# A change to a kernel

A Trainium2 kernel in raw Bass. Each change is traced through the code before it is run; then its result is given, and at the end why.

## The inputs

The reference program's inputs, by name, type and shape:

~~~text
x: float32 [2, 256, 128]
ctx_1024: float32 [2, 512, 128]
mask_BxS2_ff1: float32 [2, 512]
mask_SxS2_bk0: bool [256, 512]
mask_BxS2_ik1: int32 [2, 512]
L0_xattn_w_q: float32 [16, 128, 64]
L0_xattn_w_k: float32 [16, 128, 64]
L0_xattn_w_v: float32 [16, 128, 64]
L0_xattn_w_o: float32 [1024, 128]
L0_xattn_b_o: float32 [128]
L0_ffn_tile_sigs: float32 [8, 128]
L0_ffn_W: float32 [8, 128, 128]
L0_ffn_b: float32 [8, 128]
L1_xattn_Wq: float32 [128, 128]
L1_xattn_Wk: float32 [128, 128]
L1_xattn_Wv: float32 [128, 128]
L1_xattn_Wo: float32 [128, 128]
L1_ffn_Wq: float32 [128, 128]
L1_ffn_bq: float32 [128]
L1_ffn_Wk: float32 [128, 128]
L1_ffn_bk: float32 [128]
L1_ffn_Wv: float32 [128, 128]
L1_ffn_bv: float32 [128]
L1_ffn_Wo: float32 [128, 128]
L1_ffn_bo: float32 [128]
L1_ffn_ln1_g: float32 [128]
L1_ffn_ln1_b: float32 [128]
L1_ffn_ln2_g: float32 [128]
L1_ffn_ln2_b: float32 [128]
L1_ffn_gate_w: float32 [128, 8]
L1_ffn_gate_b: float32 [8]
L1_ffn_W1: float32 [8, 128, 512]
L1_ffn_b1: float32 [8, 512]
L1_ffn_W2: float32 [8, 512, 128]
L1_ffn_b2: float32 [8, 128]
L2_xattn_ln_gamma: float32 [128]
L2_xattn_ln_beta: float32 [128]
L2_xattn_w_q: float32 [128, 1024]
L2_xattn_w_kv: float32 [128, 2048]
L2_xattn_w_out: float32 [1024, 128]
L2_xattn_b_out: float32 [128]
L2_xattn_gate: float32 [1]
L2_ffn_weight: float32 [128, 128]
L2_ffn_bias: float32 [128]
L2_ffn_delta_w: float32 [128, 4]
L2_ffn_delta_act: float32 [1]
L3_xattn_Wq: float32 [128, 128]
L3_xattn_bq: float32 [128]
L3_xattn_Wk: float32 [128, 128]
L3_xattn_bk: float32 [128]
L3_xattn_Wv: float32 [128, 128]
L3_xattn_bv: float32 [128]
L3_ffn_attention_mask: float32 [4, 1, 512, 512]
L3_ffn_position_ids: int32 [4, 512]
L3_ffn_router_w: float32 [128, 1]
L3_ffn_router_b: float32 [1]
L3_ffn_wq: float32 [128, 128]
L3_ffn_wk: float32 [128, 128]
L3_ffn_wv: float32 [128, 128]
L3_ffn_wo: float32 [128, 128]
L3_ffn_w1: float32 [128, 512]
L3_ffn_w2: float32 [512, 128]
L3_ffn_ln1: float32 [128]
L3_ffn_ln2: float32 [128]
~~~

## The kernel

This version passes the check below. Parts that the changes do not touch are left out, as marked.

~~~python
from contextlib import ExitStack
import concourse.bass as bass
from concourse import mybir
F32 = mybir.dt.float32
F16 = mybir.dt.float16
BF16 = mybir.dt.bfloat16
I32 = mybir.dt.int32
U8 = mybir.dt.uint8
ALU = mybir.AluOpType
ACT = mybir.ActivationFunctionType
AX = mybir.AxisListType
P = 128
B, S, D = 2, 256, 128
SK = 512
NT = B * S // P
NC = B * SK // P
TOK = B * S
CTX = B * SK
H = 16
DH = 64
DN = 8
INNER = H * DH
NPAIR = INNER // P
# ... lines 24 to 29 left out
BIG = 3.0e38
LAYER_NORMS = ["L0x", "L0f", "L1x", "L1f", "L1fn", "L1gn", "L2a", "L2b", "L2fa", "L3x", "L3f"]
PARTS = ((0, 0), (1, 0), (0, 1))
SLOTS = 32
NSEL = int(0.125 * S) - 1
GS = B * SLOTS
# ... lines 36 to 38 left out
HPI = 2
UPH = B * 2
UPI = HPI * UPH
AHEAD = 3
class Attention:
    def __init__(self, name, heads, keys, dv, project=False, mask=None, scale=1.0):
        self.name, self.heads, self.keys, self.dv = name, heads, keys, dv
        self.project = project
        self.mask, self.scale = mask, scale
        self.kt = keys // P
# ... lines 49 to 58 stand in the diff
        ("L1_ffn_ln1_g", 1), ("L1_ffn_ln1_b", 1), ("L1_ffn_ln2_g", 1), ("L1_ffn_ln2_b", 1),
# ... lines 60 to 72 left out
def build(nc, A, out):
    with ExitStack() as ctx:
        def sb(name, shape, dt=F32):
            return ctx.enter_context(nc.sbuf_tensor(name, shape, dt))
        named = {}
        def sem(name):
# ... lines 79 to 86 stand in the diff
        at = {}
        def take(pe, name, b, times=1):
            at[name] = (b, fills[b])
            if fills[b]:
                pe.wait_ge(free[b], fills[b])
            fills[b] += times
            return bank[b]
        def filled(eng, name, n=0):
            b, k = at[name]
            eng.wait_ge(full[b], k + 1 + n)
            return bank[b]
        def emptied(eng, name, n=0):
            b, k = at[name]
            eng.wait_ge(free[b], k + 1 + n)
        def free_of(name):
            return free[at[name][0]]
        X = sb("X", [P, NT, D])
        ident = sb("ident", [P, P])
# ... lines 105 to 107 left out
        short = sb("short", [P, NSHORT])
# ... lines 109 to 115 stand in the diff
        bigw = sb("bigw", [P, 4, INNER])
        Amat = sb("Amat", [P, H, D])
        V = sb("V", [P, NC, INNER])
        O = sb("Oall", [P, NT, INNER])
        row_b = V[:, 6, :]
        VNH = ctxTm[:].bitcast(F16)[:, 0:CTX].rearrange("p (k d) -> p k d", k=NC)
        VNL = ctxTm[:].bitcast(F16)[:, CTX:2 * CTX].rearrange("p (k d) -> p k d", k=NC)
# ... lines 123 to 128 left out
        p3 = Amat[:, 0:4, :].rearrange("p a c -> p (a c)").rearrange("p (k j) -> p k j", j=GS)
# ... lines 130 to 137 stand in the diff
        VL = V[:, 4:8, :].rearrange("p a c -> p (a c)").bitcast(F16).rearrange("p (k c) -> p k c", k=NC)
        scores_m = sb("scores_m", [P, 4, SK])
        Sm = [scores_m[:, k, :] for k in range(4)]
# ... lines 141 to 151 left out
        rZ = sb("rZ", [P, 2, UPH])
# ... lines 153 to 156 left out
        XN = [sb(f"XN{k}", [P, NT, D]) for k in range(2)]
        XT = [sb(f"XT{k}", [P, TOK]) for k in range(2)]
        X16 = XT[1][:].bitcast(F16).rearrange("p (h t) -> p h t", h=2)
        tmp = sb("tmp", [P, NT, D])
        y_sb = sb("y_sb", [P, NT, D])
        acc = sb("acc", [P, NT, D])
# ... lines 163 to 171 left out
        W2 = [sb(f"W2_{k}", [P, NF, D]) for k in range(2)]
# ... lines 173 to 179 stand in the diff
        q_e = sb("q_e", [P, 16])
# ... lines 181 to 216 left out
        rb = sb("rb", [GS, 2 * H, DN])
# ... lines 218 to 224 stand in the diff
        h3 = sb("h3", [P, NF, GS])
# ... lines 226 to 231 left out
        P32 = [t[:].rearrange("p t d -> p (t d)") for t in (acc, y_sb)]
# ... lines 233 to 238 stand in the diff
        sc8 = sb("sc8", [P, NT, E])
        pr8 = sb("pr8", [P, NT, E])
        g88 = tmp[:, 0:2, :].rearrange("p a (t e j) -> p (a t) e j", e=E, j=E)
        h88 = tmp[:, 2:4, :].rearrange("p a (t e j) -> p (a t) e j", e=E, j=E)
# ... lines 243 to 248 stand in the diff
        for name, n in SHORT:
# ... lines 250 to 253 left out
        def wide(t):
            return t.unsqueeze(1).broadcast_to([P, NT, D])
        def heads(g):
# ... lines 257 to 319 left out
            def scores(i, j):
                u4 = i * (UPI // 4) + j // 4
                hh, b, q = j // 4, (j // 2) % 2, j % 2
                if j % 4 == 0:
                    if a.project:
                        emptied(pe, f"{n}.proj", i * HPI + hh)
                    else:
                        pe.wait_ge(sem(f"{n}.qst"), i * HPI + hh + 1)
                reuse(f"{n}.S{j % 4}", u4)
                for k, (qpart, kpart) in enumerate(PARTS):
                    q0 = qpart * TOK + b * S + q * P
                    k0 = kpart * CTX + b * a.keys
                    mm = pe.matmul(bank[f"S{j % 4}"][:, 0:a.keys], Qst[hh % 2][:, q0:q0 + P],
                                   KT[:, k0:k0 + a.keys], start=(k == 0), stop=(k == 2))
                mm.then_inc(full[f"S{j % 4}"], 1)
# ... lines 335 to 384 left out
        def run(eng, a, rounds):
# ... lines 386 to 389 left out
            rounds(0, True, False)
# ... lines 391 to 396 stand in the diff
                for c in range(chunks + 1):
# ... lines 398 to 405 left out
                    if c:
                        emptied(pe, f"{n}.oT{c - 1}")
                        for t in range(NT):
                            mm = pe.matmul(y[t][:, 0:P], OT[:, c - 1, t * P:(t + 1) * P], W(c - 1),
                                           start=(c == 1), stop=(c == chunks))
                            if c == chunks:
                                mm.then_inc(full[f"S{t}"], 1)
                return
            for c in range(chunks):
# ... lines 415 to 423 stand in the diff
            ps = take(pe, f"{n}.y", "M")
# ... lines 425 to 427 left out
            mm.then_inc(full["M"], 1)
# ... lines 429 to 444 left out
            pe_tiles(pe, f"{name}.b", "O", lambda t: ohT[:, t * P:(t + 1) * P], lambda t: rows8[:], D)
        def pe_l1x_kv(pe):
            pe.wait_ge(sem("ld.L1x"), 4 * 16)
            ps = take(pe, "L1x.wT", "T0")
            for k in range(4):
                mm = pe.transpose(ps[:, k * P:(k + 1) * P], sq[:, k, :], ident[:])
# ... lines 451 to 456 stand in the diff
            pe.transpose(ps[:, 0:NV], vec[:], ident[0:NV, 0:NV]).then_inc(full["O"], 1)
            pe.wait_ge(sem("L0f.sign"), 1)
            ps = take(pe, "L0f.sigT", "O")
            pe.transpose(ps[:, 0:E], signs[:, 1, :], ident[0:E, 0:E]).then_inc(full["O"], 1)
# ... lines 461 to 463 left out
            pe_tiles(pe, "L0f.sc", "M", lambda t: XT[1][:, t * P:(t + 1) * P], lambda t: signT[:], E)
            pe.wait_ge(sem("ld.L0f"), 3 * 16)
            for n in range(2 * NT):
# ... lines 467 to 472 left out
                pe.matmul(ps[:], XT[1][:, t * P:(t + 1) * P],
                          route_w[:, 4 * half:4 * half + 4, :].rearrange("p e d -> p (e d)"),
                          start=True, stop=True).then_inc(full[f"S{n % 4}"], 1)
        def pe_l1x(pe):
            pe.wait_ge(sem("L3f.posf"), 1)
            ps = take(pe, "L3f.pos", "O")
            pe.transpose(ps[:, 0:NT], pos_f[:], ident[0:NT, 0:NT]).then_inc(full["O"], 1)
            pe_wide_values(pe, "L2", range(0, 2), "T0 T1")
# ... lines 481 to 487 stand in the diff
            for g in range(2):
                pe_one(pe, f"{name}.k{g}", f"S{g}", wk, ctxT[:, g * 512:(g + 1) * 512])
            for g in range(2):
# ... lines 491 to 494 left out
                mm.then_inc(full[f"S{2 + g}"], 1)
        def pe_l1f(pe):
            pe_ln(pe, "L1f", XN[1])
            emptied(pe, "L1f.xt")
            pe.wait_ge(sem("ld.L1f"), 4 * 16)
# ... lines 500 to 506 stand in the diff
            emptied(pe, "L1g.xt")
            pe.wait_ge(sem("ld.moe"), 2 * 16)
            pe_tiles(pe, "L1f.gate", "M", lambda t: XT[0][:, t * P:(t + 1) * P], lambda t: gate_w[:], E)
# ... lines 510 to 571 left out
            pe_tiles(pe, "L2f.y", "M", lambda t: XT[0][:, t * P:(t + 1) * P], lambda t: sqT[:, 4, :], D)
# ... lines 573 to 660 left out
            pe_tiles(pe, "L3f.sc", "M", lambda t: pickT[:, t * P:(t + 1) * P], lambda t: o3[:], D)
        @block.tensor
        def _(pe):
            pe.wait_ge(sem("ident"), 2)
# ... lines 665 to 687 left out
        def act_copy(act, name, dst, n=512):
            ps = filled(act, name)
            nc.scalar.copy(dst, ps[:, 0:n]).then_inc(free_of(name), 1)
        def act_high(act, name, dst, bias=None, scale=1.0):
            ps = filled(act, name)
            src = ps[:] if len(dst.shape) == 2 else ps[:].rearrange("p (k d) -> p k d", d=dst.shape[-1])
            if bias is None:
                ins = nc.scalar.mul(dst, src, scale)
            else:
                ins = nc.scalar.activation(dst, src, ACT.Identity, bias=bias)
            ins.then_inc(sem(f"high_{at[name][0]}"), 1)
            highs[name] = high_count[at[name][0]] = high_count.get(at[name][0], 0) + 1
        def act_wide_prep(act, L):
            for g in range(4):
                dst = wqT if g // 2 == 0 else wkT
# ... lines 703 to 710 left out
        def act_attention(act, a, last_mask=None):
            n = a.name
            def evac(i, j):
                ps = filled(act, f"{n}.T{j % 2}", affine(i, j, UPI, 2))
                if a.shared and j % 2:
                    if not isinstance(i, int) or i * UPI + j >= 4:
                        act.wait_ge(sem(f"{n}.split"), affine(i, j, UPI, 2) - 1)
                    nc.scalar.copy(P32[j // 2 % 2], ps[:]).then_inc(free[f"T{j % 2}"], 1)
# ... lines 719 to 728 stand in the diff
                if j % UPH == 0 and (not isinstance(i, int) or i * HPI + j // UPH >= 2):
# ... lines 730 to 736 stand in the diff
                filled(act, f"{n}.proj", h)
# ... lines 738 to 740 left out
                nc.scalar.mul(Qst[hh % 2][:, 0:TOK], bank["M"][:], a.scale).then_inc(sem(f"{n}.qhigh"), 1)
# ... lines 742 to 748 left out
            if a.project:
                proj(0, 0)
# ... lines 751 to 756 stand in the diff
        def act_context_kv(act, name, bias=None):
            for g in range(2):
# ... lines 759 to 765 stand in the diff
            def gelus(i, k2):
# ... lines 767 to 785 left out
        def _(act):
# ... lines 787 to 790 left out
            act_attention(act, L0X)
# ... lines 792 to 797 stand in the diff
            act.wait_ge(sem("ld.short"), 16 * len(SHORT))
            nc.scalar.activation(tanh_g[:], shortp["L2_xattn_gate"], ACT.Tanh).then_inc(sem("L2x.tanh"), 1)
            act.wait_ge(sem("L2f.delta"), 1)
            nc.scalar.activation(dexp[:], dlt[:], ACT.Tanh, scale=4.0).then_inc(sem("L2f.tanh"), 1)
            act.wait_ge(sem("L2f.tanh"), 1)
            nc.scalar.activation(dlt[:], dexp[:], ACT.Exp, scale=0.5 * LN2).then_inc(sem("L2f.dexp"), 1)
# ... lines 804 to 817 stand in the diff
            act_moe(act)
# ... lines 819 to 836 left out
        def _(dve):
            chain, told = [0], [0]
            def link(ins):
                chain[0] += 1
                ins.then_inc(sem("dve_chain"), 1)
                dve.wait_ge(sem("dve_chain"), chain[0])
# ... lines 843 to 845 left out
            def ln(name, src, dst, meanwhile=()):
                for t in range(NT):
                    ins = dve.bn_stats(ln_st[:, t, :], src[:, t, :])
                link(ins)
                for t in range(NT):
                    ins = dve.bn_aggr(ln_mv[:, t, :], ln_st[:, t, :])
                link(ins)
                dve.tensor_scalar(ln_ve[:], ln_mv[:, :, 1], EPS, None, ALU.add).then_inc(sem("ln.var"), 1)
                for step in meanwhile:
                    step()
                dve.wait_ge(sem("ln.rstd"), LAYER_NORMS.index(name) + 1)
                for t in range(NT):
                    dve.tensor_scalar(dst[:, t, :], src[:, t, :], ln_mv[:, t, 0:1], ln_rs[:, t:t + 1],
                                      ALU.subtract, ALU.mult).then_inc(sem(f"{name}.xn"), 1)
            def copy(name, dst, n=512):
                ps = filled(dve, name)
                dve.tensor_copy(dst, ps[:, 0:n]).then_inc(free_of(name), 1)
            def low(name, dst, high, bias=None, scale=None):
                ps = filled(dve, name)
                dve.wait_ge(sem(f"high_{at[name][0]}"), highs[name])
                src = ps[:] if len(dst.shape) == 2 else ps[:].rearrange("p (k d) -> p k d", d=dst.shape[-1])
                if bias is not None:
                    ins = dve.scalar_tensor_tensor(out=dst, in0=src, scalar=bias, in1=high, op0=ALU.add,
                                                   op1=ALU.subtract)
                elif scale is not None:
                    ins = dve.scalar_tensor_tensor(out=dst, in0=src, scalar=scale, in1=high, op0=ALU.mult,
                                                   op1=ALU.subtract)
                else:
                    ins = dve.tensor_tensor(dst, src, high, ALU.subtract)
                ins.then_inc(free_of(name), 1)
            def halves(high, rest, src):
                link(dve.tensor_copy(high, src))
                return dve.tensor_tensor(rest, src, high, ALU.subtract)
# ... lines 879 to 883 left out
            def mask_prep():
                dve.wait_ge(sem("ld.mask_in"), 16)
                for q in range(2):
# ... lines 887 to 897 stand in the diff
                    ps = filled(dve, f"{n}.S{j % 4}", affine(i, j, UPI, 4))
                    if a.mask and (not isinstance(i, int) or i * UPI + j >= 4):
                        dve.wait_ge(sem(f"{n}.exp"), i * UPI + j - 3)
                    mxc, nmc = mx[:, j % 4:j % 4 + 1], nm[:, j % 4:j % 4 + 1]
                    k = f"{n}.stat"
                    if a.mask is None:
                        dve.tensor_reduce(nmc, ps[:, 0:a.keys], AX.X, ALU.max, negate=True)\
                            .then_inc(sem(f"{n}.max"), 1)
                        return
                    if a.mask == "zero":
                        dve.wait_ge(sem(f"{n}.zeros"), i * UPI + j + 1)
                        add = zero_m[j % 2]
# ... lines 910 to 919 stand in the diff
                        negate(i, j)
# ... lines 921 to 924 left out
                def negate(i, j):
                    mxc, nmc = mx[:, j % 4:j % 4 + 1], nm[:, j % 4:j % 4 + 1]
                    emptied(dve, f"{n}.S{j % 4}", affine(i, j, UPI, 4))
                    dve.tensor_scalar(nmc, mxc, -2.0, 0.5, ALU.mult, ALU.mult).then_inc(sem(f"{n}.max"), 1)
                def evac(i, j):
                    ps = bank[f"T{j % 2}"]
                    dve.wait_ge(sem(f"{n}.high"), (affine(i, j, UPI, 2) if a.shared else i * UPI + j) + 1)
                    dve.tensor_tensor(PTL[j % 4][:, 0:a.keys], ps[:, 0:a.keys], PTH[j % 4][:, 0:a.keys],
                                      ALU.subtract).then_inc(free[f"T{j % 2}"], 1)
                def proj(h, hh):
                    dve.wait_ge(sem(f"{n}.qhigh"), h + 1)
                    dve.scalar_tensor_tensor(out=Qst[hh % 2][:, TOK:2 * TOK], in0=bank["M"][:], scalar=a.scale,
                                             in1=Qst[hh % 2][:, 0:TOK], op0=ALU.mult, op1=ALU.subtract)\
                        .then_inc(free["M"], 1)
# ... lines 939 to 954 stand in the diff
                                      rZ[:, hh % 2, :].unsqueeze(2).broadcast_to([P, UPH, a.dv]), ALU.mult)\
                        .then_inc(free["O"], 1)
# ... lines 957 to 988 left out
                nr = a.units // UPI
# ... lines 990 to 995 stand in the diff
                    for step in between[k:k + 1]:
# ... lines 997 to 1004 left out
            def choose(src, count):
# ... lines 1006 to 1010 left out
                link(dve.tensor_tensor(h88, h88, before[:].unsqueeze(1).broadcast_to([P, NT, E, E]), ALU.mult))
# ... lines 1012 to 1022 stand in the diff
                dve.tensor_copy(dlt[:, 4:8], shortp["L2_ffn_delta_act"].broadcast_to([P, 4]))
# ... lines 1024 to 1032 stand in the diff
                emptied(dve, "L0f.sc")
                choose(sc8, 1)
                tell(sem("L0f.factors"))
                done = [0] * NT
                for pair in range(0, 2 * NT, 2):
                    if pair == NT:
                        copy_rows("L0f.cT")
                    for k in range(4):
                        for n in (pair, pair + 1):
# ... lines 1042 to 1048 left out
                            ins = dve.scalar_tensor_tensor(out=X[:, t, :], in0=bank[f"S{t}"][:, k * P:(k + 1) * P],
# ... lines 1050 to 1063 left out
            def copy_rows(name):
                ps = filled(dve, name)
                dve.tensor_copy(ohT[:], ps[0:E, :]).then_inc(free_of(name), 1)
            def l1x():
                ln("L1x", X, XN[0], lows("L2", range(0, 1)))
                wide_low("L2", 1)
# ... lines 1070 to 1076 stand in the diff
                    dve.wait_ge(sem("moe.hhigh"), NF * (2 * i + k2) + k + 1)
# ... lines 1078 to 1085 left out
            def l1f():
# ... lines 1087 to 1091 left out
                link(dve.tensor_scalar(Zt[:], ps[:], colp["L1_ffn_bq"], float(DN) ** -0.5, ALU.add, ALU.mult))
# ... lines 1093 to 1103 stand in the diff
                                  ALU.add).then_inc(free_of("L1f.y"), 1)
# ... lines 1105 to 1267 left out
            def rms(src, gain, k):
# ... lines 1269 to 1271 left out
                    .then_inc(sem("L3f.ms"), 1)
# ... lines 1273 to 1278 stand in the diff
                link(dve.memset(block_m[:], -1.0e30))
                for r in range(2):
                    dve.memset(par[r * GS:(r + 1) * GS, r:r + 1], 1.0)
                    for b in range(B):
                        p0 = r * GS + b * SLOTS
                        ins = dve.memset(block_m[p0:p0 + SLOTS, b * SLOTS:b * SLOTS + NSEL], 0.0)
                for k in range(4):
                    ins = dve.memset(inv[:, k:k + 1], 10000.0 ** (-k / 4.0))
# ... lines 1287 to 1422 left out
            dve.wait_ge(sem("ld.mask"), 16)
# ... lines 1424 to 1429 stand in the diff
            out_copies(L0X, NPAIR)
# ... lines 1431 to 1444 left out
            tell(sem("done"))
        @block.gpsimd
        def _(pool):
# ... lines 1448 to 1450 left out
            def stage_A(a, L):
# ... lines 1452 to 1456 left out
                def stage(i, k):
                    filled(pool, f"{n}.proj", i * HPI + k)
                    pool.tensor_copy(Ast[k][:], Amat[:, bass.ds(i * HPI + k + 2, 1), :].rearrange("p a d -> p (a d)"))\
                        .then_inc(sem(f"{n}.ast"), 1)
# ... lines 1461 to 1468 left out
                def rounds(i, first, last):
                    for j in range(1, UPI, 2):
                        if j % 4 == 1 and not last:
                            stage(i, j // 4)
# ... lines 1473 to 1491 stand in the diff
                               pattern=[[-1, P]], channel_multiplier=1).then_inc(sem("ident"), 1)
            pool.wait_ge(sem("half"), 1)
            rstd("L0x")
            pool.memset(heads_of[:], float(DN) ** -0.5).then_inc(sem("consts"), 1)
# ... lines 1496 to 1499 left out
                               pattern=[[-DN, H]], channel_multiplier=1).then_inc(sem("pconst"), 1)
# ... lines 1501 to 1504 left out
            pool.wait_ge(sem("pconst"), 1)
            pool.affine_select(out=heads_of[:], in_=heads_of[:], compare_op=ALU.is_ge, fill=0.0, base=DN - 1,
                               pattern=[[DN, H]], channel_multiplier=-1).then_inc(sem("pconst"), 1)
            pool.iota(slot_i[:], [[1, SLOTS]], base=0, channel_multiplier=0).then_inc(sem("pconst"), 1)
            pool.wait_ge(sem("pconst"), 3)
            pool.tensor_copy(slot_f[:], slot_i[:]).then_inc(sem("pconst"), 1)
            pool.wait_ge(sem("pconst"), 4)
# ... lines 1512 to 1514 left out
            pool.memset(s_half[:], -0.5).then_inc(sem("pconst"), 1)
            pool.wait_ge(sem("pconst"), 5)
# ... lines 1517 to 1526 stand in the diff
                if not first:
                    filled(pool, f"moe.y{k2}", i - 1)
                src = W2[k2][:].rearrange("p k d -> p (k d)")
# ... lines 1530 to 1634 left out
            sp.wait_ge(sem("done"), 1)
# ... lines 1636 to 1660 left out
~~~

## The check

Each version is built for the chip and then run in the instruction-level simulator with its race detector on. The run must end, and the outputs must be finite and agree with the reference within bounds. A version can fail by a data race, a semaphore race, a deadlock, NaN or inf, wrong values, a read of memory that it has not written, or a refusal by the build. The simulator fills memory that was never written with NaN and refuses most reads of bytes that still belong to an earlier tile. The race detector takes semaphore waits and drains, with what follows from them, as order. Queue order serves between TensorE's matmuls and transposes, except in the row-tile case below; on another engine it does not order a compute instruction's write after an earlier compute instruction's read, whatever the distance. It also counts as data races, when nothing orders them, two engines on one PSUM bank and 32-partition quadrant, reads included; two matmuls from different row tiles of one tiling mode into one bank and quadrant; and two Pool instructions in which different Q7 cores both read or both write the same 16 partitions, the cores being counted from each operand's start partition. A wait on an engine's compute instruction covers its earlier compute instructions. Most reads of SBUF or PSUM bytes last written under another tensor's name are refused, padding included.

## Change 1, to the kernel above

~~~diff
--- before.py
+++ after.py
@@ -49,10 +49,22 @@
         self.shared = mask == "zero"
         self.units = heads * UPH
 L0X = Attention("L0x", H, SK, DH, project=True, mask="zero", scale=1.0 / DH)
-L1X = Attention("L1x", H, SK, DN, mask="full")
-L1F = Attention("L1f", H, S, DN)
 L2X = Attention("L2x", H, SK, DH, project=True, scale=DH ** -0.5)
 L3X = Attention("L3x", 1, SK, D, mask="row")
+class Packed:
+    def __init__(self, name, keys, mask=False):
+        self.name, self.keys, self.mask = name, keys, mask
+        self.kt = keys // P
+        self.spi = self.kt
+        self.slots = NG * B * self.spi
+        self.lead = self.spi + 2
+HG = 4
+NG = H // HG
+HR = P // HG
+VR = DN + 1
+MSCALE = 64.0
+L1X = Packed("L1x", SK, mask=True)
+L1F = Packed("L1f", S)
 def affine(i, j, per, div):
     return i * (per // div) + j // div
 ROWS = [("L0_xattn_b_o", 1), ("L0_ffn_b", E), ("L1_ffn_bv", 1), ("L1_ffn_bo", 1),
@@ -79,8 +91,10 @@
             if name not in named:
                 named[name] = ctx.enter_context(nc.semaphore(name.replace(".", "_")))
             return named[name]
-        bank = {b: ctx.enter_context(nc.psum_tensor(f"ps{b}", [P, 512], F32))
-                for b in ["S0", "S1", "S2", "S3", "T0", "T1", "O", "M"]}
+        bank = {b: ctx.enter_context(nc.psum_tensor(f"ps{b}", [P, 512], F32))[:] for b in ["S0", "S1", "O", "M"]}
+        pairs = [ctx.enter_context(nc.psum_tensor(f"pspair{k}", [P, 2, 512], F32)) for k in range(2)]
+        for k, b in enumerate(["S2", "S3", "T0", "T1"]):
+            bank[b] = pairs[k // 2][:, k % 2, :]
         full = {b: sem(f"full_{b}") for b in bank}
         free = {b: sem(f"free_{b}") for b in bank}
         fills = {b: 0 for b in bank}
@@ -109,7 +123,9 @@
         one = sb("one", [P, 1])
         minus_half = sb("minus_half", [P, NT])
         heads_of = sb("heads_of", [P, H])
-        heads_one = sb("heads_one", [P, H])
+        ident16 = sb("ident16", [P, P], F16)
+        identb = sb("identb", [P, P], BF16)
+        key_one = sb("key_one", [P, HG + 1])
         before = sb("before", [P, E, E])
         ctxT = sb("ctxT", [P, CTX])
         ctxTm = sb("ctxTm", [P, CTX])
@@ -130,8 +146,9 @@
         p3T = Amat[0:GS, 8:16, :]
         Ast = [sb(f"Ast{k}", [P, D]) for k in range(2)]
         Qst = [sb(f"Qst{k}", [P, 2 * TOK], F16) for k in range(2)]
-        Pb = [sb(f"Pb{k}", [P, SK]) for k in range(4)]
-        PT = [sb(f"PT{k}", [P, SK]) for k in range(4)]
+        PP = sb("PP", [P, 8, SK])
+        Pb = [PP[:, k, :] for k in range(4)]
+        PT = [PP[:, 4 + k, :] for k in range(4)]
         PTH = [PT[k][:].bitcast(F16)[:, 0:SK] for k in range(4)]
         PTL = [PT[k][:].bitcast(F16)[:, SK:2 * SK] for k in range(4)]
         VH = V[:, 0:4, :].rearrange("p a c -> p (a c)").bitcast(F16).rearrange("p (k c) -> p k c", k=NC)
@@ -173,7 +190,6 @@
         mask_in = sb("mask_in", [P, 2, SK], U8)
         mask_b = sb("mask_b", [P, 2, SK])
         mask_n = sb("mask_n", [P, 2, SK], BF16)
-        any_key = sb("any_key", [P, 2])
         mask_i = sb("mask_i", [P, CTX], I32)
         tanh_g = sb("tanh_g", [P, 1])
         q_am = sb("q_am", [P, 16])
@@ -218,7 +234,7 @@
         qkT = sb("qkT", [P, 2, GS])
         mx3 = sb("mx3", [P, H // 2])
         rz3 = sb("rz3", [P, H // 2, 2])
-        o3p = sb("o3p", [P, D])
+        o3p = Amat[:, 5, :]
         o3 = sb("o3", [GS, D])
         o3T = sb("o3T", [P, GS])
         x1 = sb("x1", [GS, D])
@@ -233,6 +249,16 @@
         KN = kT1[:].bitcast(F16)
         q16 = qT1[:].bitcast(F16)
         route_w = Amat[:, 0:E, :]
+        Qaug = [Qst[g // 2][:, (g % 2) * TOK:(g % 2 + 1) * TOK] for g in range(NG)]
+        Kaug = scores_m[:].rearrange("p a c -> p (a c)").bitcast(F16).rearrange("p (g c) -> p g c", g=NG)
+        Qm = [Ast[k][:].bitcast(F16) for k in range(2)]
+        ON = O[:, 0, 0:NT * D].rearrange("p (t d) -> p t d", t=NT)
+        Vaug = O[:, 1:3, :].rearrange("p a c -> p (a c)")[:, 0:NC * H * VR].rearrange("p (k h d) -> p k h d", k=NC, h=H)
+        RSEL = O[:, 3, :].bitcast(F16).rearrange("p (s h x) -> p s h x", s=4, h=H)
+        m16 = Amat[:, 8:10, :].rearrange("p a c -> p (a c)").bitcast(F16).rearrange("p (k q c) -> p k q c", k=2, q=2)
+        maskT = Amat[:, 10:14, :].rearrange("p a c -> p (a c)").bitcast(BF16).rearrange("p (k q) -> p k q", k=SK // P)
+        PX = [PP[:, 2 * k:2 * k + 2, :] for k in range(4)]
+        Osb = tmp[:].rearrange("p t d -> p (t d)")
         OTN = PT[0][:]
         wrow = PT[0][:].rearrange("p (t j) -> p t j", t=NT)
         pickT = PT[1][0:GS, :]
@@ -243,6 +269,9 @@
         rk8 = sb("rk8", [P, NT, E])
         oh8 = sb("oh8", [P, NT, E])
         small = sb("small", [P, 64])
+        nmx = sb("nmx", [P, 2, 8])
+        mq = sb("mq", [P, 8])
+        zq = sb("zq", [P, NT, HG])
         rowp = {n: rows[:, ROW_AT[n], :] for n, _ in ROWS}
         colp = {n: cols[:, E * NF + k:E * NF + k + 1] for k, n in enumerate(COLS)}
         shortp, k0 = {}, 0
@@ -391,6 +420,122 @@
             with eng.Fori(1, nr - 1) as i:
                 rounds(i, False, False)
             rounds(nr - 1, False, True)
+        turns = ["S0", "S1", "M"]
+        turn_of = {}
+        def ring(pe, a, name):
+            k = turn_of[a.name] = turn_of.get(a.name, -1) + 1
+            return take(pe, name, turns[k % 3]), full[turns[k % 3]]
+        def selector(s, g):
+            return RSEL[:, s, HG * g:HG * g + HG, :].rearrange("p j x -> p (j x)")
+        def pe_packed(pe, a, last_v):
+            n, kt, spi = a.name, a.kt, a.spi
+            KX = Kaug[:, :, 0:B * a.keys]
+            def repeat_q(g, ps, done):
+                for k in range(2):
+                    mm = pe.matmul(ps[:], selector(k, g), q16[:, k * TOK:(k + 1) * TOK], start=(k == 0), stop=(k == 1))
+                mm.then_inc(done, 1)
+            def repeat_k(g, c, ps, done):
+                for k in range(2):
+                    mm = pe.matmul(ps[:], selector(2 + k, g), KN[:, k * CTX + c * 512:k * CTX + (c + 1) * 512],
+                                   start=(k == 0), stop=(k == 1))
+                mm.then_inc(done, 1)
+            def natural(ns):
+                it, s = divmod(ns, spi)
+                g, b = divmod(it, B)
+                if s == 0 and b == 0:
+                    emptied(pe, f"{n}.RQ{g}")
+                    for c in range(B * a.keys // 512):
+                        emptied(pe, f"{n}.RK{g}.{c}")
+                for w in (2 * s, 2 * s + 1):
+                    ps, done = ring(pe, a, f"{n}.N{it}.{w}")
+                    j = w % HG
+                    r = slice(HR * j, HR * j + 3 * DN)
+                    for k, qt in enumerate((w // HG,) if kt == 4 else (0, 1)):
+                        mm = pe.matmul(ps[:, k * a.keys:(k + 1) * a.keys],
+                                       Qaug[g][r, b * S + qt * P:b * S + (qt + 1) * P],
+                                       KX[r, g, b * a.keys:(b + 1) * a.keys], start=True, stop=True)
+                    mm.then_inc(done, 1)
+            def turn_max(it):
+                ps, done = ring(pe, a, f"{n}.mT{it}")
+                pe.wait_ge(sem(f"{n}.m16"), it + 1)
+                for q in range(2):
+                    mm = pe.transpose(ps.bitcast(F16)[:, q * P:(q + 1) * P], m16[:, it % 2, q, :], ident16[:])
+                mm.then_inc(done, 1)
+            def scores(k):
+                it, s = divmod(k, spi)
+                g, b = divmod(it, B)
+                c, hp = divmod(s, 2)
+                if k >= 2:
+                    pe.wait_ge(sem(f"{n}.exp"), k - 1)
+                dst = pairs[k % 2]
+                if a.mask:
+                    for hh in range(2):
+                        pe.matmul(dst[:, hh, :], ident16[:], maskT[:, 2 * c:2 * c + 2, :].rearrange("p k q -> p (k q)"),
+                                  start=True, stop=False)
+                if s == 0:
+                    emptied(pe, f"{n}.mT{it}")
+                for cc in range(2):
+                    for hh in range(2):
+                        j = 2 * hp + hh
+                        r = slice(HR * j, HR * j + 3 * DN + 2)
+                        key = b * a.keys + (2 * c + cc) * P
+                        mm = pe.matmul(dst[:, hh, cc * S:(cc + 1) * S], KX[r, g, key:key + P], Qm[it % 2][r, :],
+                                       start=not a.mask, stop=(not a.mask or cc == 1))
+                mm.then_inc(sem(f"{n}.st"), 1)
+            def values(k):
+                it, s = divmod(k, spi)
+                g, b = divmod(it, B)
+                c = s // 2
+                pe.wait_ge(sem(f"{n}.exp"), k + 2)
+                if g and b == 0 and c == 0:
+                    pe.wait_ge(sem(f"{n}.out"), g)
+                for cc in range(2):
+                    kc = 2 * c + cc
+                    for j in range(HG):
+                        mm = pe.matmul(bank["O"][HR * j:HR * j + VR, b * S:(b + 1) * S], Vaug[:, b * kt + kc, HG * g + j, :],
+                                       PX[(k + j // 2) % 4][:, j % 2, cc * S:(cc + 1) * S],
+                                       start=(kc == 0), stop=(kc == kt - 1))
+                mm.then_inc(sem(f"{n}.pv"), 1)
+            def turn_out(g):
+                ps, done = ring(pe, a, f"{n}.ot{g}")
+                pe.wait_ge(sem(f"{n}.out"), g + 1)
+                for t in range(NT):
+                    mm = pe.transpose(ps[:, t * P:(t + 1) * P], Osb[:, t * P:(t + 1) * P], ident[:])
+                mm.then_inc(done, 1)
+            halves = B * a.keys // 512
+            pe.wait_ge(sem(f"{n}.keys"), 1)
+            pe.wait_ge(sem("sel"), 5)
+            ps = take(pe, f"{n}.RQ0", "S2")
+            repeat_q(0, ps, full["S2"])
+            for c in range(halves):
+                ps = take(pe, f"{n}.RK0.{c}", ("S3", "T0")[c])
+                repeat_k(0, c, ps, full[("S3", "T0")[c]])
+            for b in ("S2", "S3", "T0", "T1", "O"):
+                if fills[b]:
+                    pe.wait_ge(free[b], fills[b])
+            for k in range(-a.lead, a.slots + 2):
+                if (k + 1) % spi == 0 and 0 <= (k + 1) // spi < NG * B:
+                    turn_max((k + 1) // spi)
+                if 0 <= k < a.slots:
+                    scores(k)
+                if k + a.lead < a.slots:
+                    natural(k + a.lead)
+                if k == 1:
+                    for v in last_v:
+                        emptied(pe, v)
+                if k >= 2 and k % 2 == 0:
+                    values(k - 2)
+                g, r = divmod(k + a.lead + 4, B * spi)
+                if 1 <= g < NG:
+                    if r == 0:
+                        ps, done = ring(pe, a, f"{n}.RQ{g}")
+                        repeat_q(g, ps, done)
+                    elif r <= halves:
+                        ps, done = ring(pe, a, f"{n}.RK{g}.{r - 1}")
+                        repeat_k(g, r - 1, ps, done)
+                g, r = divmod(k - 1, B * spi)
+                if r == 0 and 1 <= g <= NG:
+                    turn_out(g - 1)
         def pe_out(pe, a, W, chunks):
             n = a.name
             if chunks > 1:
@@ -415,9 +560,9 @@
                 b = f"T{c % 2}"
                 ps = take(pe, f"{n}.oT{c}", b)
                 if c == 0:
-                    emptied(pe, f"{n}.O", a.heads - 1)
+                    emptied(pe, f"{n}.ot{NG - 1}")
                 for t in range(NT):
-                    mm = pe.transpose(ps[:, t * P:(t + 1) * P], O[:, t, c * P:(c + 1) * P], ident[:])
+                    mm = pe.transpose(ps[:, t * P:(t + 1) * P], ON[:, t, :], ident[:])
                 mm.then_inc(full[b], 1)
             for c in range(chunks):
                 emptied(pe, f"{n}.oT{c}")
@@ -451,6 +596,13 @@
             mm.then_inc(full["T0"], 1)
             emptied(pe, "L1x.wT")
             pe_context_kv(pe, "L1x", sqT[:, 1, :], sqT[:, 2, :])
+            ps = take(pe, "L1x.mask", "T1")
+            pe.wait_ge(sem("mask"), 1)
+            for k in range(SK // P):
+                for q in range(2):
+                    mm = pe.transpose(ps.bitcast(BF16)[:, (2 * k + q) * P:(2 * k + q + 1) * P],
+                                      mask_n[:, q, k * P:(k + 1) * P], identb[:])
+            mm.then_inc(full["T1"], 1)
         def pe_l0f(pe):
             pe.wait_ge(sem("ld.vec"), 16 * (1 + len(COLS)))
             ps = take(pe, "vec", "O")
@@ -481,7 +633,7 @@
             pe_ln(pe, "L1x", XN[0])
             emptied(pe, "L1x.xt")
             pe_one(pe, "L1x.q", "M", sqT[:, 0, :], XT[0][:])
-            pe_attention(pe, L1X, KN, XT[0], ["L1x.v0", "L1x.v1"])
+            pe_packed(pe, L1X, ["L1x.v0", "L1x.v1"])
             pe_out(pe, L1X, lambda c: sqT[:, 3, :], 1)
             pe_wide_values(pe, "L2", range(2, 6))
         def pe_context_kv(pe, name, wk, wv):
@@ -500,7 +652,7 @@
             pe_one(pe, "L1f.q", "M", sq[:, 4, :], XT[1][:])
             pe_one(pe, "L1f.k", "S0", sq[:, 5, :], XT[1][:])
             pe_tiles(pe, "L1f.v", "S1", lambda t: XT[1][:, t * P:(t + 1) * P], lambda t: sq[:, 6, :], D)
-            pe_attention(pe, L1F, KN, XT[1], ["L1f.v"])
+            pe_packed(pe, L1F, ["L1f.v"])
             pe_out(pe, L1F, lambda c: sq[:, 7, :], 1)
             pe_wide_values(pe, "L2", range(6, 8), "T0 T1")
             pe_ln(pe, "L1g", XN[0])
@@ -719,10 +871,7 @@
                     return
                 nc.scalar.copy(PTH[j % 4][:, 0:a.keys], ps[:, 0:a.keys]).then_inc(sem(f"{n}.high"), 1)
             def exps(i, j):
-                if a.mask == "full":
-                    emptied(act, f"{n}.S{j % 4}", affine(i, j, UPI, 4))
-                else:
-                    act.wait_ge(sem(f"{n}.max"), i * UPI + j + 1)
+                act.wait_ge(sem(f"{n}.max"), i * UPI + j + 1)
                 if not isinstance(i, int) or i * UPI + j >= 4:
                     b, base = at[f"{n}.T{j % 2}"]
                     act.wait_ge(full[b], base + affine(i, j - 4, UPI, 2) + 1)
@@ -730,7 +879,6 @@
                     emptied(act, f"{n}.O", i * HPI + j // UPH - 2)
                 src = Sm[j % 4] if a.mask else bank[f"S{j % 4}"]
                 nc.scalar.activation(Pb[j % 4][:, 0:a.keys], src[:, 0:a.keys], ACT.Exp, bias=nm[:, j % 4:j % 4 + 1],
-                                     scale=-1.0 if a.mask == "full" else 1.0,
                                      accum_out=Z[:, j % (2 * UPH):j % (2 * UPH) + 1])\
                     .then_inc(sem(f"{n}.exp") if a.mask else free[f"S{j % 4}"], 1)
             def proj(h, hh):
@@ -751,6 +899,40 @@
                 proj(1, 1)
             exps(0, 0)
             run(act, a, rounds)
+        def act_packed(act, a):
+            n, spi = a.name, a.spi
+            KX = Kaug[:, :, 0:B * a.keys]
+            halves = B * a.keys // 512
+            def repeated_q(g):
+                act_copy(act, f"{n}.RQ{g}", Qaug[g])
+            def repeated_k(g, c):
+                ps = filled(act, f"{n}.RK{g}.{c}")
+                nc.scalar.activation(KX[:, g, c * 512:(c + 1) * 512], ps[:], ACT.Identity, bias=key_one[:, HG:HG + 1])\
+                    .then_inc(free_of(f"{n}.RK{g}.{c}"), 1)
+            def exps(k):
+                act.wait_ge(sem(f"{n}.st"), k + 1)
+                if k >= 4:
+                    act.wait_ge(sem(f"{n}.pv"), (k - 4) // 2 + 1)
+                nc.scalar.activation(PX[k % 4], pairs[k % 2][:], ACT.Exp).then_inc(sem(f"{n}.exp"), 1)
+            act.wait_ge(sem("keyone"), 1)
+            repeated_q(0)
+            for c in range(halves):
+                repeated_k(0, c)
+            for k in range(-a.lead, a.slots + 2):
+                if 0 <= k < a.slots:
+                    exps(k)
+                g, r = divmod(k + a.lead + 4, B * spi)
+                if 1 <= g < NG:
+                    if r == 0:
+                        repeated_q(g)
+                    elif r <= halves:
+                        repeated_k(g, r - 1)
+                g, r = divmod(k, B * spi)
+                if r == 0 and 1 <= g <= NG:
+                    act.wait_ge(sem(f"{n}.pv"), g * B * spi // 2)
+                    if g > 1:
+                        filled(act, f"{n}.ot{g - 2}")
+                    nc.scalar.copy(Osb, bank["O"][:]).then_inc(sem(f"{n}.out"), 1)
         def act_out(act, a, chunks):
             for c in range(0, chunks, 2):
                 act_copy(act, f"{a.name}.oT{c}", OT[:, c, :] if chunks > 1 else OTN)
@@ -759,7 +941,9 @@
                 act_high(act, f"{name}.k{g}", KN[:, g * 512:(g + 1) * 512], bias)
             if name == "L1x":
                 for g in range(2):
-                    act_high(act, f"{name}.v{g}", VNH[:, 4 * g:4 * g + 4, :])
+                    ps = filled(act, f"{name}.v{g}")
+                    nc.scalar.copy(Vaug[:, 4 * g:4 * g + 4, :, 0:DN].rearrange("p k h d -> p (k h) d"),
+                                   ps[:].rearrange("p (k d) -> p k d", d=DN)).then_inc(free_of(f"{name}.v{g}"), 1)
         def act_moe(act):
             act.wait_ge(sem("moe.centred"), 1)
             nc.scalar.activation(pr8[:], sc8[:], ACT.Exp).then_inc(sem("moe.exp"), 1)
@@ -792,6 +976,9 @@
             act_out(act, L0X, NPAIR)
             act_copy(act, "L1x.wT", sqT[:, 0:4, :].rearrange("p k d -> p (k d)"))
             act_context_kv(act, "L1x")
+            ps = filled(act, "L1x.mask")
+            act.wait_ge(sem("L0x.ast"), H)
+            nc.scalar.copy(maskT.rearrange("p k q -> p (k q)"), ps.bitcast(BF16)).then_inc(free_of("L1x.mask"), 1)
             act.wait_ge(sem("ld.L0f"), 3 * 16)
             nc.scalar.sign(signs[:, 1, :], signs[:, 0, :]).then_inc(sem("L0f.sign"), 1)
             act_copy(act, "L0f.xt", XT[1][:])
@@ -804,14 +991,14 @@
             act_wide_values(act, "L2", range(0, 2))
             act_copy(act, "L1x.xt", XT[0][:])
             act_high(act, "L1x.q", q16[:, 0:TOK], scale=float(DN) ** -0.5)
-            act_attention(act, L1X)
+            act_packed(act, L1X)
             act_out(act, L1X, 1)
             act_wide_values(act, "L2", range(2, 6))
             act.wait_ge(sem("L3f.angle"), 1)
             nc.scalar.activation(xw[:, :, D + 1:NXW], ang[:], ACT.Sin).then_inc(sem("L3f.trig"), 1)
             act_copy(act, "L1f.xt", XT[1][:])
             act_high(act, "L1f.k", KN[:, 0:TOK], colp["L1_ffn_bk"])
-            act_attention(act, L1F)
+            act_packed(act, L1F)
             act_out(act, L1F, 1)
             act_wide_values(act, "L2", range(6, 8))
             act_copy(act, "L1g.xt", XT[0][:])
@@ -887,11 +1074,9 @@
                     ins = dve.tensor_copy(P32[q], mask_in[:, q, :])
                 link(ins)
                 for q in range(2):
-                    dve.tensor_reduce(any_key[:, q:q + 1], P32[q], AX.X, ALU.max)
                     ins = dve.tensor_scalar(mask_n[:, q, :], P32[q], 0.0, -1.0e9, ALU.is_equal, ALU.mult)
-                link(ins)
-                dve.wait_ge(sem("pconst"), 5)
-                dve.tensor_scalar(heads_one[:], heads_of[:], 0.0, None, ALU.is_gt).then_inc(sem("heads"), 1)
+                ins.then_inc(sem("mask"), 1)
+                dve.wait_ge(sem("mask"), 1)
             def attention(a, bias=None):
                 n = a.name
                 def stat(i, j):
@@ -910,10 +1095,6 @@
                     else:
                         add = bias(j)
                     dve.memset(small[:, 56 + j % 4:57 + j % 4], 0.0)
-                    if a.mask == "full":
-                        dve.tensor_tensor_reduce(Sm[j % 4][:, 0:a.keys], ps[:, 0:a.keys], add, -1.0, BIG, ALU.add,
-                                                 ALU.min, nmc).then_inc(free[f"S{j % 4}"], 1)
-                        return
                     dve.tensor_tensor_reduce(Sm[j % 4][:, 0:a.keys], ps[:, 0:a.keys], add, 1.0, -BIG, ALU.add,
                                              ALU.max, mxc).then_inc(free[f"S{j % 4}"], 1)
                     if a.mask != "zero":
@@ -939,16 +1120,9 @@
                 def recip(i, hh):
                     k = hh % 2
                     dve.reciprocal(rZ[:, k, :], Z[:, k * UPH:(k + 1) * UPH]).then_inc(sem(f"{n}.rz"), 1)
-                    if a.mask == "full":
-                        dve.wait_ge(sem(f"{n}.rz"), 2 * (i * HPI + hh) + 1)
-                        dve.tensor_tensor(rZ[:, k, :].rearrange("p (b q) -> p b q", b=B),
-                                          rZ[:, k, :].rearrange("p (b q) -> p b q", b=B),
-                                          any_key[:].unsqueeze(1).broadcast_to([P, B, 2]), ALU.mult)\
-                            .then_inc(sem(f"{n}.rz"), 1)
                 def norm(i, hh):
                     ps = filled(dve, f"{n}.O", i * HPI + hh)
-                    each = 2 if a.mask == "full" else 1
-                    dve.wait_ge(sem(f"{n}.rz"), each * (i * HPI + hh + 1))
+                    dve.wait_ge(sem(f"{n}.rz"), i * HPI + hh + 1)
                     col = (i * HPI + hh) * a.dv
                     dve.tensor_tensor(O[:, :, bass.ds(col, a.dv)],
                                       ps[:, 0:UPH * a.dv].rearrange("p (t v) -> p t v", t=UPH),
@@ -990,6 +1164,59 @@
                 head = (nr - 1, HPI - 1) if nr else (0, 0)
                 recip(*head)
                 norm(*head)
+            def packed(a):
+                n, spi, kt = a.name, a.spi, a.kt
+                def stat(ns, k):
+                    it, s = divmod(ns, spi)
+                    w = 2 * s + k
+                    ps = filled(dve, f"{n}.N{it}.{w}")
+                    if not a.mask:
+                        dve.tensor_reduce(nmx[:, it % 2, 2 * w:2 * w + 2], ps[:].rearrange("p (q c) -> p q c", q=2), AX.X,
+                                          ALU.max, negate=True).then_inc(free_of(f"{n}.N{it}.{w}"), 1)
+                        return
+                    if ns:
+                        emptied(dve, f"{n}.N{(ns - 1) // spi}.{2 * ((ns - 1) % spi) + k}")
+                    dve.tensor_tensor_reduce(P32[w % 2], ps[:], mask_n[:, w // HG, :], -1.0, BIG, ALU.add, ALU.min,
+                                             nmx[:, it % 2, w:w + 1]).then_inc(free_of(f"{n}.N{it}.{w}"), 1)
+                def spread(it):
+                    emptied(dve, f"{n}.N{it}.{2 * spi - 1}")
+                    link(dve.tensor_scalar(mq[:], nmx[:, it % 2, :], 1.0 / MSCALE, 60000.0, ALU.mult, ALU.min))
+                    src = mq[:].rearrange("p (q j) -> p q j" if kt == 4 else "p (j q) -> p q j", q=2)
+                    dst = m16[:, it % 2, :, :].rearrange("p q (j x) -> p q j x", x=HR)
+                    link(dve.tensor_copy(dst[:, :, :, 3 * DN], src))
+                    dve.tensor_tensor(dst[:, :, :, 3 * DN + 1], src, dst[:, :, :, 3 * DN], ALU.subtract)\
+                        .then_inc(sem(f"{n}.m16"), 1)
+                def with_max(it):
+                    g, b = divmod(it, B)
+                    ps = filled(dve, f"{n}.mT{it}")
+                    if it >= 2:
+                        dve.wait_ge(sem(f"{n}.st"), (it - 1) * spi)
+                    dve.tensor_tensor(Qm[it % 2], ps.bitcast(F16)[:, 0:S], Qaug[g][:, b * S:(b + 1) * S], ALU.add)\
+                        .then_inc(free_of(f"{n}.mT{it}"), 1)
+                def norm(g):
+                    ps = filled(dve, f"{n}.ot{g}")
+                    if g:
+                        emptied(dve, f"{n}.ot{g - 1}")
+                    o4 = ps[:].rearrange("p (t j x) -> p t j x", t=NT, j=HG)
+                    link(dve.tensor_scalar(zq[:], o4[:, :, :, DN], 1e-9, None, ALU.max))
+                    link(dve.reciprocal(zq[:], zq[:]))
+                    dst = ON[:, :, HG * DN * g:HG * DN * (g + 1)].rearrange("p t (j d) -> p t j d", j=HG)
+                    dve.tensor_tensor(dst, o4[:, :, :, 0:DN], zq[:].unsqueeze(3).broadcast_to([P, NT, HG, DN]), ALU.mult)\
+                        .then_inc(free_of(f"{n}.ot{g}"), 1)
+                dve.wait_ge(sem("sel"), 5)
+                for k in range(-a.lead + 1, a.slots + 3):
+                    ns = k + a.lead - 1
+                    if ns < a.slots:
+                        stat(ns, 0)
+                    if (k + 1) % spi == 0 and 0 <= (k + 1) // spi < NG * B:
+                        with_max((k + 1) // spi)
+                    if ns < a.slots:
+                        stat(ns, 1)
+                    if (k + 2) % spi == 0 and 0 <= (k + 2) // spi < NG * B:
+                        spread((k + 2) // spi)
+                    g, r = divmod(k - 2, B * spi)
+                    if r == 0 and 1 <= g <= NG:
+                        norm(g - 1)
             def out_copies(a, chunks, between=()):
                 for k, c in enumerate(range(1, chunks, 2)):
                     copy(f"{a.name}.oT{c}", OT[:, c, :])
@@ -1012,11 +1239,8 @@
                 link(dve.tensor_tensor(g88, g88, h88, ALU.add))
                 link(dve.tensor_reduce(rk8[:], g88, AX.X, ALU.add))
                 link(dve.tensor_scalar(oh8[:], rk8[:], count - 0.5, None, ALU.is_lt))
-            def l1x_low(g, k):
-                if k == "k":
-                    low(f"L1x.k{g}", KN[:, CTX + g * 512:CTX + (g + 1) * 512], KN[:, g * 512:(g + 1) * 512])
-                else:
-                    low(f"L1x.v{g}", VNL[:, 4 * g:4 * g + 4, :], VNH[:, 4 * g:4 * g + 4, :])
+            def l1x_low(g):
+                low(f"L1x.k{g}", KN[:, CTX + g * 512:CTX + (g + 1) * 512], KN[:, g * 512:(g + 1) * 512])
             def l0f():
                 dve.wait_ge(sem("ld.short"), 16 * len(SHORT))
                 dve.wait_ge(sem("ld.L2f"), 2 * 16)
@@ -1024,9 +1248,7 @@
                 dve.tensor_copy(dlt[:, 0:4], dexp[:, 0:4]).then_inc(sem("L2f.delta"), 1)
                 dve.wait_ge(sem("ld.pos"), 2 * 16)
                 dve.tensor_copy(pos_f[:], pos_i[:]).then_inc(sem("L3f.posf"), 1)
-                ln("L0f", X, XN[1], [lambda: l1x_low(0, "k"), lambda: l1x_low(1, "k")])
-                for g in range(2):
-                    l1x_low(g, "v")
+                ln("L0f", X, XN[1], [lambda: l1x_low(0), lambda: l1x_low(1)])
                 copy("vec", cols[:], NV)
                 copy("L0f.sigT", signT[:], E)
                 copy("L0f.sc", sc8[:].rearrange("p t e -> p (t e)"), NT * E)
@@ -1070,7 +1292,7 @@
                 l3_angles()
                 low("L1x.q", q16[:, TOK:2 * TOK], q16[:, 0:TOK], scale=float(DN) ** -0.5)
                 tell(sem("L1x.keys"))
-                attention(L1X, lambda j: mask_n[:, j % 2, :])
+                packed(L1X)
                 add_out("L1x.y")
             def hidden_low(i, k2):
                 for k in range(NF):
@@ -1093,11 +1315,11 @@
                 halves(q16[:, 0:TOK], q16[:, TOK:2 * TOK], Zt[:]).then_inc(free_of("L1f.q"), 1)
                 low("L1f.k", KN[:, CTX:CTX + TOK], KN[:, 0:TOK], bias=colp["L1_ffn_bk"])
                 ps = filled(dve, "L1f.v")
-                link(dve.tensor_tensor(tmp[:], ps[:].rearrange("p (t d) -> p t d", t=NT),
-                                       wide(rowp["L1_ffn_bv"]), ALU.add))
-                halves(VNH[:, 0:NT, :], VNL[:, 0:NT, :], tmp[:]).then_inc(free_of("L1f.v"), 1)
+                dve.tensor_tensor(Vaug[:, 0:NT, :, 0:DN], ps[:].rearrange("p (t h d) -> p t h d", t=NT, d=DN),
+                                  wide(rowp["L1_ffn_bv"]).rearrange("p t (h d) -> p t h d", d=DN), ALU.add)\
+                    .then_inc(free_of("L1f.v"), 1)
                 tell(sem("L1f.keys"))
-                attention(L1F)
+                packed(L1F)
                 link(dve.tensor_tensor(XN[1][:], XN[1][:], wide(rowp["L1_ffn_ln1_b"]), ALU.add))
                 ps = filled(dve, "L1f.y")
                 dve.tensor_tensor(y_sb[:], ps[:].rearrange("p (t d) -> p t d", t=NT), wide(rowp["L1_ffn_bo"]),
@@ -1273,6 +1495,15 @@
                 dve.wait_ge(sem("L3f.rms"), k)
                 dve.scalar_tensor_tensor(out=hn[:], in0=src, scalar=ss[:, 2:3], in1=rowp[gain][0:GS, :],
                                          op0=ALU.mult, op1=ALU.mult).then_inc(sem("L3f.hn"), 1)
+            def packed_constants():
+                dve.wait_ge(sem("ident"), 2)
+                dve.tensor_copy(ident16[:], ident[:]).then_inc(sem("ident"), 1)
+                dve.tensor_copy(identb[:], ident[:]).then_inc(sem("ident"), 1)
+                link(dve.tensor_reduce(key_one[:, 0:HG], ident[:].rearrange("p (j x) -> p j x", x=HR)[:, :, 3 * DN:3 * DN + 2],
+                                       AX.X, ALU.add))
+                link(dve.tensor_reduce(key_one[:, HG:HG + 1], key_one[:, 0:HG], AX.X, ALU.add))
+                dve.tensor_scalar(key_one[:, HG:HG + 1], key_one[:, HG:HG + 1], MSCALE, None, ALU.mult)\
+                    .then_inc(sem("keyone"), 1)
             def l3_constants():
                 dve.memset(pick[:], 0.0)
                 dve.memset(par[:], 0.0)
@@ -1424,6 +1655,7 @@
             link(dve.tensor_tensor(ctxTm[:], ctxT[:], maskf, ALU.mult))
             halves(KW[:, 0:CTX], KW[:, CTX:2 * CTX], ctxTm[:]).then_inc(sem("L0x.keys"), 1)
             mask_prep()
+            packed_constants()
             for n in range(2 * NC):
                 wide_low("L0", n)
             attention(L0X)
@@ -1473,19 +1705,19 @@
                         if a.shared:
                             split(i, j)
                 run(pool, a, rounds)
-            def stage_heads(a, q):
-                n = a.name
-                emptied(pool, q)
-                pool.wait_ge(sem("heads"), 1)
-                def stage(h, k):
-                    pool.tensor_tensor(Qst[k][:], q16, heads_one[:, bass.ds(h, 1)].broadcast_to([P, 2 * TOK]), ALU.mult)\
-                        .then_inc(sem(f"{n}.qst"), 1)
-                for h in range(2):
-                    stage(h, h)
-                with pool.Fori(1, a.heads // 2) as i:
-                    for k in range(2):
-                        filled(pool, f"{n}.S3", 2 * i + k - 2)
-                        stage(2 * i + k, k)
+            def selectors():
+                filled(pool, f"L0x.oT{NPAIR - 1}")
+                pool.memset(O[:, 3, :], 0.0).then_inc(sem("sel"), 1)
+                pool.memset(Vaug[:, :, :, DN], 1.0).then_inc(sem("sel"), 1)
+                pool.memset(Amat[:, 8:10, :], 0.0).then_inc(sem("sel"), 1)
+                pool.wait_ge(sem("sel"), 3)
+                rows8 = ident[:].rearrange("p (h d) -> p h d", d=DN)
+                pool.tensor_copy(RSEL[:, 0, :, 0:DN], rows8).then_inc(sem("selq"), 1)
+                pool.tensor_copy(RSEL[:, 0, :, 2 * DN:3 * DN], rows8).then_inc(sem("selq"), 1)
+                pool.tensor_copy(RSEL[:, 1, :, DN:2 * DN], rows8).then_inc(sem("selq"), 1)
+                pool.tensor_copy(RSEL[:, 2, :, 0:DN], rows8).then_inc(sem("selq"), 1)
+                pool.tensor_copy(RSEL[:, 2, :, DN:2 * DN], rows8).then_inc(sem("sel"), 1)
+                pool.tensor_copy(RSEL[:, 3, :, 2 * DN:3 * DN], rows8).then_inc(sem("sel"), 1)
             pool.memset(ident[:], 0.0).then_inc(sem("ident"), 1)
             pool.wait_ge(sem("ident"), 1)
             pool.affine_select(out=ident[:], in_=ident[:], compare_op=ALU.not_equal, fill=1.0, base=0,
@@ -1517,10 +1749,9 @@
             pool.wait_ge(sem("consts"), 6)
             stage_A(L0X, "L0")
             rstd("L0f")
+            selectors()
             rstd("L1x")
-            stage_heads(L1X, "L1x.q")
             rstd("L1f")
-            stage_heads(L1F, "L1f.q")
             rstd("L1fn")
             def split_W2(i, k2, first):
                 pool.wait_ge(sem(f"ld.W2_{k2}"), 16 * (i + 1))
~~~

### Trace

Step 1. Hunks in order.
- L1X and L1F become `Packed`: `spi = kt`, so 4 slots per (group, batch) for L1x and 2 for L1f; slots 32 and 16; `lead` 6 and 4.
- PSUM: S0, S1, O, M stay single banks; S2/S3 and T0/T1 become two-bank tensors.
- SBUF: `heads_one`, `any_key`, `o3p` go; `ident16`, `identb`, `key_one`, `nmx`, `mq`, `zq` come; `Pb`/`PT` become slices of `PP`.
- Views: `Qaug` on Qst, `Kaug` on scores_m, `Qm` on Ast, `ON`/`Vaug`/`RSEL` on O, `m16`/`maskT` on Amat, `PX` on PP, `Osb` on tmp; `o3p` moves to Amat[:,5].
- PE: `pe_packed`, `pe_out` waits, mask transposes. ACT: `act_packed`, V copies, mask copy. DVE: `packed`, `mask_prep`, `packed_constants`, `l1x_low` without V. Pool: `selectors` replaces `stage_heads`.

Step 2. Do the views fit? `Kaug` has 4·512 fp32 = 4096 fp16 = 4·1024. `Vaug` needs 8·16·9 = 1152 of O's 2048. `RSEL` needs 4·16·32 = 2048 fp16, exactly one row of 1024 fp32. `m16` needs 512 fp16 = 256 fp32. `maskT` needs 1024 bf16 = 512 fp32. `Qm` is 256 fp16 = S. All fit. SBUF growth is about a hundred bytes, and the total is not printed.

Step 3. Constants. Pool waits `filled(pool, f"L0x.oT{NPAIR - 1}")`, so PE has read all of O before `memset(O[:, 3, :])`. Three memsets bring `sel` to 3, `wait_ge(sem("sel"), 3)` follows, and the last two copies bring it to 5. Are the four `selq` copies covered? They precede the fifth `sel` increment on Pool, and a wait covers earlier instructions. All operands are full-partition, so every core keeps its own partitions. No `selq` wait is needed.

Step 4. `ident` rises to 4, and nothing printed waits on 3 or 4. Does PE read `identb` too early? `mask` is signalled before `packed_constants`, so that wait alone is not enough. But L1x's mask transposes follow all of L0X on PE, which waits on DVE work issued after `packed_constants`. That orders the read. `key_one` is linked throughout and ends at 64 on rows 32j+24 and 32j+25; ACT waits `keyone`.

Step 5. Mask. `mask_n` is bf16, transposed with bf16 `identb` into bf16 PSUM: 8·128 elements fill one bank. ACT waits `L0x.ast` ≥ 16 before writing Amat 10:14. PE sees the copy through `pe.wait_ge(free[b], fills[b])` for T1. Then `ident16` (fp16) multiplies `maskT` (bf16). Is mixing them legal? The Trainium skill does not say that the two 16-bit formats must match; neither operand is fp32.

Step 6. Ring S0, S1, M, for L1x near k = 6..9. PE at k=6: N0, N1, RQ. k=7: mT, N0, N1, RK0. k=8: N0, N1, RK1. k=9: N0, N1, ot.
- mT(7) reuses N0(6), freed by `stat(ns, 0)` at DVE step 7, ahead of `with_max`.
- N0(7) reuses N1(6), freed by `stat(ns, 1)` after `with_max`, whose mT is already issued.
- N1(7) reuses RQ, freed by ACT at step 6. RK0 reuses mT. RK1 reuses RK0 (ACT step 7). ot(9) reuses RK1, which ACT empties before copying O.
No cycle appears.

Step 7. Ring for L1f, where k = 5 has five takes: mT, N0, N1, RK, ot. mT reuses N0 of the step before; N0 reuses N1 of that step; N1 reuses RQ; RK reuses mT; ot reuses this step's N0, which DVE frees at the start of its next step, before `norm`. At k+1, N0 reuses N1 and N1 reuses RK; at k+2, mT reuses ot after `norm`. First trip: k=-4 takes S0, S1, then M for RQ1; DVE starts at k=-3 with ns=0. It closes too.

Step 8. Maxima. `spread(it)` at DVE k=it·spi-2 has ns=(it+1)·spi-1, so every window is counted; PE's `turn_max` at k=it·spi-1 waits `m16`. `nmx` and `mq` reuse is covered by `emptied` plus links. `m16[it%2]` is rewritten only after `with_max(it-2)` waited for its transpose. `Qm` waits `st ≥ (it-1)*spi`.

Step 9. Arithmetic. Q rows hold high, low, high; K rows high, high, low: hh + lh + hl. Rows 24 and 25 give 64·(-max/64). The `kt == 4` order is (q j), otherwise (j q), matching both `nmx` layouts. A fully masked row clamps to 60000, exp gives 0, Z is raised to 1e-9, and the output is 0, which replaces `any_key`.

Step 10. Scores banks. The mask matmul starts both banks over 512 columns, and the head matmuls then accumulate. Is this a row-tile conflict? In each bank `hh` both `cc` matmuls use the same j; the mask matmul spans all rows, a different mode. Reuse after two slots waits `exp ≥ k-1`. Unmasked, the second `start` clears only bits, by the Trainium skill's PSUM page, and nothing accumulates afterwards.

Step 11. Values. Outputs go to partitions 32j..32j+8, four quadrants; batch 0's sum ends before batch 1's start clears bits. `exp ≥ k+2` covers the slot pair. `PX` reuse waits `pv ≥ (k-4)//2+1`. The last: values(30) at k=32, `pv` 16, ACT's copy at k=32, `turn_out(3)` at 33, `norm(3)` at 34, all inside the ranges.

Step 12. Does `nc.scalar.copy(Osb, bank["O"][:])` read unwritten PSUM on partitions 9..31 of a quadrant? `pe_tiles(pe, f"{name}.b", "O", ...)` with width D writes that bank over NT·D = 512 columns, apparently in the L0f phase before L1x (its caller is not printed). Those transposed columns are then ignored by `norm`. Next group's values wait `out ≥ g`.

Step 13. Vaug. ACT's V copies wait `full` from PE matmuls issued after L0X's O transposes. L1f's DVE write has three free dims, one PSUM input, and comes after L1x's output. `last_v` is emptied at k=1, before the first values at k=2. With `stage_heads` gone, its `qst` and `heads` waits leave the L1 path with it.

Step 14. Whether L2's rewrite of Amat or Ast, or L3's neighbours of `o3p`, overlap these lives stands in left-out lines, and nothing printed shows a clash.

Step 15. No fault found. The riskiest new access is the O-bank evacuation and reuse, closed by `pe.wait_ge(sem(f"{n}.out"), g)`. Lesser doubts are the fp16/bf16 matmul and unseen Amat lifetimes. The forecast is a pass.

Verdict before the run: it passes the check (chance of passing: 75 in 100).

### Result

The version passed the check. It also gave the right result on a Trainium2 chip.

## Why change 1 passed

A near version failed with a data race:

~~~text
RaceCondition: Single-core race (core 0)
WRITE(acc) without proper synchronization with prior op WRITE(acc) which is DVE instruction #557, but this WRITE is only synchronized with DVE instructions through #556.
Prior Instruction I-5682 : DVE TENSOR_TENSOR_REDUCE_ADD_MIN wait:S[full_S0]>=27 out=[dt.float32@acc_set:[[512, 128], [1, 512]], dt.float32@nmx_set:[[16, 128], [1, 1]]] in=[dt.float32@psS0_set:[[512, 128], [1, 512]], dt.bfloat16@mask_n_set:[[1024, 128], [1, 512]], 300000000000000000000000000000000000000, -1] isa_opcode=174 verify=True op_name=TENSOR_TENSOR_REDUCE_ADD_MIN rd1_en=True subdim=0 shape=CustomDveShape.TTSS imm2=0.0 row=2 perf_max=0 stateful=False 
[cut]
~~~

From that version to this one:

~~~diff
--- before.py
+++ after.py
@@ -471,7 +471,6 @@
                 if a.mask:
                     for hh in range(2):
-                        for cc in range(2):
-                            pe.matmul(dst[:, hh, cc * S:(cc + 1) * S], ident16[:], maskT[:, 2 * c + cc, :],
-                                      start=(cc == 0), stop=False)
+                        pe.matmul(dst[:, hh, :], ident16[:], maskT[:, 2 * c:2 * c + 2, :].rearrange("p k q -> p (k q)"),
+                                  start=True, stop=False)
                 if s == 0:
                     emptied(pe, f"{n}.mT{it}")
@@ -482,5 +481,5 @@
                         key = b * a.keys + (2 * c + cc) * P
                         mm = pe.matmul(dst[:, hh, cc * S:(cc + 1) * S], KX[r, g, key:key + P], Qm[it % 2][r, :],
-                                       start=not a.mask, stop=True)
+                                       start=not a.mask, stop=(not a.mask or cc == 1))
                 mm.then_inc(sem(f"{n}.st"), 1)
             def values(k):
@@ -1176,4 +1175,6 @@
                                           ALU.max, negate=True).then_inc(free_of(f"{n}.N{it}.{w}"), 1)
                         return
+                    if ns:
+                        emptied(dve, f"{n}.N{(ns - 1) // spi}.{2 * ((ns - 1) % spi) + k}")
                     dve.tensor_tensor_reduce(P32[w % 2], ps[:], mask_n[:, w // HG, :], -1.0, BIG, ALU.add, ALU.min,
                                              nmx[:, it % 2, w:w + 1]).then_inc(free_of(f"{n}.N{it}.{w}"), 1)
@@ -1195,4 +1196,6 @@
                 def norm(g):
                     ps = filled(dve, f"{n}.ot{g}")
+                    if g:
+                        emptied(dve, f"{n}.ot{g - 1}")
                     o4 = ps[:].rearrange("p (t j x) -> p t j x", t=NT, j=HG)
                     link(dve.tensor_scalar(zq[:], o4[:, :, :, DN], 1e-9, None, ALU.max))
~~~

The easiest place to break is the masked branch of `stat`. It writes a whole 512-column scratch, `P32[w % 2]`, and with `w = 2 * s + k` every slot's `k = 0` window lands in `acc` and every `k = 1` window in `y_sb`. So each `tensor_tensor_reduce` overwrites what the same-parity one wrote a slot earlier, on the same engine.

The line that keeps it right is `emptied(dve, f"{n}.N{(ns - 1) // spi}.{2 * ((ns - 1) % spi) + k}")`. It waits on the `free` increment that the previous same-parity reduce makes on completion: at `ns = 1, k = 0` that is N0.0, at `ns = 4, k = 0` it is N0.6.

The near version lacks it. Its message names a WRITE(acc) whose prior op is DVE #557, a reduce with `mask_n` input and `acc` and `nmx` outputs, while order is known only through #556. The second instruction is cut; likely it is the next even window's reduce.

The deciding rule comes from the message: DVE queue order alone does not order these two writes. The Trainium skill's VectorE page agrees as far as same-engine read-after-write goes. The unmasked branch returns before touching `P32`.

The trace in hindsight. The verdict rested on steps 6 to 11, whose rings close and whose range and fill counts hold on recount. Step 8 came nearest, closing `nmx` and `mq`, but no step tested the rewrite of `P32[w % 2]`, the place where the near version failed; the quoted riskiest access was the O bank instead.

Step 12 rested on a caller of `pe_tiles` that is not printed, and step 14 on left-out lines about later `Amat` and `Ast` use. The pass and the right result on the chip settle those for this build, along with step 5's doubt about multiplying fp16 `ident16` by bf16 `maskT`.

To carry over. When a change adds a Vector reduce that must also write a full-size output into alternating scratch, find for each rewrite the wait that covers the previous write of that same scratch, even if nobody reads it.
